# A change to a kernel

A Trainium2 kernel in raw Bass. Each change is traced through the code before it is run; then its result is given, and at the end why.

## The inputs

From the reference program:

~~~python
kernel_name = 'mk_lm_tower_d1_tok_ids512_r4_d8a1a0'
~~~

The reference program's inputs, by name, type and shape:

~~~text
x: int32 [2, 1024]
L0_tok_emb_table: float32 [50257, 128]
L0_tok_gate_table: float32 [50257, 1]
L0_tok_expert_w: float32 [5, 128, 128]
L0_tok_expert_b: float32 [5, 128]
L0_attn_A_log: float32 [2, 128, 16]
L0_attn_W_B: float32 [2, 128, 16]
L0_attn_b_B: float32 [2, 16]
L0_attn_W_C: float32 [2, 128, 16]
L0_attn_b_C: float32 [2, 16]
L0_attn_W_dt: float32 [2, 128, 128]
L0_attn_b_dt: float32 [2, 128]
L0_attn_D_skip: float32 [2, 128]
L0_attn_W_mix: float32 [2, 128, 128]
L0_attn_b_mix: float32 [2, 128]
L0_attn_ln_g: float32 [2, 128]
L0_attn_ln_b: float32 [2, 128]
L0_attn_W_dec: float32 [128, 128]
L0_attn_b_dec: float32 [128]
L0_ffn_Wr: float32 [128, 8]
L0_ffn_br: float32 [8]
L0_ffn_W1: float32 [8, 128, 512]
L0_ffn_b1: float32 [8, 512]
L0_ffn_W2: float32 [8, 512, 128]
L0_ffn_b2: float32 [8, 128]
~~~

## The kernel

This version passes the check below. Parts that the changes do not touch are left out, as marked.

~~~python
import concourse.bass as bass
from concourse import mybir
from contextlib import ExitStack
F32, BF16 = mybir.dt.float32, mybir.dt.bfloat16
I32, U32 = mybir.dt.int32, mybir.dt.uint32
ALU = mybir.AluOpType
ACT = mybir.ActivationFunctionType
AX = mybir.AxisListType
class Chain:
    def __init__(self, engine, semaphore):
        self.engine, self.semaphore, self.count = engine, semaphore, 0
    def mark(self, instruction):
        instruction.then_inc(self.semaphore, 1)
        self.count += 1
        return self.count
    def need(self, count):
        self.engine.wait_ge(self.semaphore, count)
    def link(self, instruction):
        self.need(self.mark(instruction))
def tower_kernel(nc, ids, emb_gate, tok_w, tok_b, A_log, W_B, b_B, W_C, b_C, W_dt, b_dt,
                 D_skip, W_mix, b_mix, ln_g, ln_b, W_dec, b_dec, Wr, br, W1, b1, W2, b2, out):
    P = 128
    VOCAB, D = emb_gate.shape[0], emb_gate.shape[1] - 1
    NT = ids.shape[1]
    T = NT * P
    NSEQ, L = 2, T // 2
    NL = A_log.shape[1]
    NS = A_log.shape[2]
    ET = tok_w.shape[1]
    NE = Wr.shape[1]
    FF = W1.shape[2]
    FC = FF // P
    TOPK = 2
    CAP = -(-5 * T * TOPK // (4 * NE))
    ROWS = NE * CAP
    ST = CAP // P
    HALF = 512
    TPG = HALF // D
    NG = NT // TPG
    NPH = NL * NSEQ
    GU = 4
    NQ = NS // GU
    EPS = 1e-5
    STEP = D // ET
    EXACT = float(2 ** 23)
    N_LOADS = 14
    assert ROWS % P == 0 and CAP % P == 0 and NS == 16
    x_rows = nc.dram_tensor("x_rows", [ROWS, D], F32, kind="Internal").ap()
    y_rows = nc.dram_tensor("y_rows", [ROWS, D], F32, kind="Internal").ap()
    c_dram = nc.dram_tensor("c_dram", [NPH, NS, L], F32, kind="Internal").ap()
    ctx = ExitStack()
    with ctx:
        def sb(name, shape, dt=F32):
            return ctx.enter_context(nc.sbuf_tensor(name, shape, dt))
        def sem(name):
            return ctx.enter_context(nc.semaphore(name))
        ident = sb("ident", [P, P])
        iota_d = sb("iota_d", [P, P])
        sel = sb("sel", [P, NS, P], BF16)
        tri = sb("tri", [P, P], BF16)
        ones_bf = sb("ones_bf", [P, P], BF16)
# ... lines 62 to 65 left out
        eps_col = sb("eps_col", [P, 1])
        one_col = sb("one_col", [P, 1])
        tokw = sb("tokw", [P, ET, D])
        tokb_rep = sb("tokb_rep", [ET * 8, D])
        tokb_sel = sb("tokb_sel", [ET * 8, 8, D])
        negA = sb("negA", [P, NL, NS])
        wbc = sb("wbc", [P, NL, P])
        bbc = sb("bbc", [P, NL])
        wdt = sb("wdt", [P, NL, D])
        wmix = sb("wmix", [P, NL, D])
        cols = sb("cols", [P, 5, NL])
# ... lines 77 to 87 left out
        gate_i = sb("gate_i", [P, NT], I32)
        ge = sb("ge", [P, NT, ET - 1])
        oh = sb("oh", [P, NT, ET])
        ohT = sb("ohT", [ET * 8, P])
        tok = sb("tok", [P, NT, D])
        stats = sb("stats", [P, NT, 6])
        mv = sb("mv", [P, NT, 2])
# ... lines 95 to 97 left out
        du = sb("du", [P, 2, L])
        bc = sb("bc", [P, L])
        rest = sb("rest", [96, L])
        part = sb("part", [96, L], BF16)
        split = [sb(f"split{i}", [96, L], BF16) for i in range(2)]
# ... lines 103 to 105 left out
        work = sb("work", [P, 2, L])
# ... lines 107 to 109 left out
        ps = ctx.enter_context(nc.psum_tensor("ps", [P, 8 * HALF], F32))
        def bank(i, n=1):
            return ps[:, i * HALF:(i + n) * HALF]
# ... lines 113 to 145 left out
        into = sb("into", [P, TOPK, NT], U32)
        outof = sb("outof", [P, TOPK, NT], U32)
        (ids_in, tok_in, weights_in, wbc_in, wbc_zero, idx_ready, consts_ready, zero_ready, zeroed, negA_ready,
         filled, ident_ready, tokb_ready, shift_ready,
         mean_ready, bmix_mean, folded, masked, xT_ready, xT_copied, oh_ready, ohT_ready, ohT_copied, bias_ready,
         bias_copied, y_tok_ready, combined, var_ready, rstd_ready, z_ready, zT_ready, hT_ready,
         dt_psum, dt_parts, dt_ready, bc_psum, bc_ready, c_stored, split_first, split_second, split_ready,
         b_ready, a_ready, u_done, scanned, g_ready, y_added, y_ready, gelu_done, mixed, squared, centred, var_psum,
         rstd_psum, z_psum, z_scaled, h_next, bdec_added, dec_psum, tok_done, var2_ready, rstd2_ready, z2_ready,
         z2T_ready, z2T_copied, logits_ready, shifted, exped, counted, pos_ready, idx_made, scattered,
         xeT_ready, xeT_copied, hid_psum, hid_ready, out_psum, out_copied, out_ready, out_stored,
         chain_dve, chain_pool, chain_act) = [sem(name) for name in """
            ids_in tok_in weights_in wbc_in wbc_zero idx_ready consts_ready zero_ready zeroed negA_ready
            filled ident_ready tokb_ready shift_ready
            mean_ready bmix_mean folded masked xT_ready xT_copied oh_ready ohT_ready ohT_copied bias_ready
            bias_copied y_tok_ready combined var_ready rstd_ready z_ready zT_ready hT_ready
            dt_psum dt_parts dt_ready bc_psum bc_ready c_stored split_first split_second split_ready
            b_ready a_ready u_done scanned g_ready y_added y_ready gelu_done mixed squared centred var_psum
            rstd_psum z_psum z_scaled h_next bdec_added dec_psum tok_done var2_ready rstd2_ready z2_ready
# ... lines 165 to 167 left out
        emb_in = [sem(f"emb_in{i}") for i in range(NSEQ)]
# ... lines 169 to 174 left out
        def halves(ap):
            return [ap[:, h * HALF:(h + 1) * HALF] for h in range(2)]
        def tokens(p):
            return slice((p % NSEQ) * L, (p % NSEQ + 1) * L)
        def h_in(p):
            return hT[p // NSEQ % 2][:, tokens(p)]
        def h_out(p):
            return hT[(p // NSEQ + 1) % 2][:, tokens(p)]
        def units_of(engine, pieces, pair):
            def behind(n):
                for piece in pieces.get(n, []) if isinstance(n, int) else []:
                    piece()
            for q in range(NQ):
                n0 = GU * q
                if any(n in pieces for n in range(n0, n0 + GU - 1)):
                    for i in range(0, GU, 2):
                        pair(n0 + i, q, i, behind)
                        behind(n0 + i + 1)
                else:
                    with engine.Fori(0, GU // 2) as k:
                        pair(2 * k + n0, q, 2 * k, behind)
                    behind(n0 + GU - 1)
        H_RING, A_RING, G_RING = GU, GU, GU
        HID_RING, OUT_RING = 2, 1
        Y_LAG = 2
        PE_POST = (2, 4)
        PE_PREP = (9, 11)
        ACT_POST = (3, 5, 8, 10)
        ACT_PREP = (13, 14, 15)
        DVE_POST = (6, 8)
        DVE_PREP = (11, 13)
        POOL_DT = 14
        def two_banks(p):
            return bank(4 + 2 * (p % 2), 2)
        @block.sync
        def _(sp):
            sp.dma_start(ids_sb[:, :], ids).then_inc(ids_in, 16)
            sp.dma_start(tokw[:, :, :], tok_w).then_inc(tok_in, 16)
            sp.dma_start(tokb_rep[:, :], tok_b).then_inc(tok_in, 16)
            loads = [(wmix[:, :, :], W_mix), (negA[:, :, :], A_log), (wdt[:, :, :], W_dt),
                     (wdec[:, :], W_dec), (wr[:, :], Wr), (b1_sb[:, :, :], b1),
                     (bdec_bc[:, :], b_dec.broadcast_to([P, D])), (br_bc[:, :], br.broadcast_to([P, NE])),
# ... lines 217 to 219 left out
            for dst, src in loads:
                sp.dma_start(dst, src).then_inc(weights_in, 16)
            sp.wait_ge(wbc_zero, 2)
            for i, (w, b) in enumerate(((W_B, b_B), (W_B, b_B), (W_B, b_B), (W_C, b_C))):
                sp.dma_start(wbc[:, :, 32 * i:32 * i + NS], w).then_inc(wbc_in, 16)
                sp.dma_start(bbc[32 * i:32 * i + NS, :], b).then_inc(wbc_in, 16)
            sp.wait_ge(zero_ready, 1)
            sp.dma_start(x_rows.rearrange("(p n) d -> p (n d)", p=P), zero).then_inc(zeroed, 16)
            for p in range(NPH):
                sp.wait_ge(bc_ready, 2 * (p + 1))
                sp.dma_start(c_dram[p, :, :], bc[96:96 + NS, :]).then_inc(c_stored, 16)
                sp.wait_ge(c_stored, 16 * (p + 1))
                if p == 0:
                    sp.wait_ge(hT_ready, NG)
                    sp.wait_ge(zeroed, 16)
                for q in range(NQ):
                    if p > 0:
                        sp.wait_ge(g_ready, H_RING + NS * (p - 1) + GU * (q + 1))
                    sp.dma_start(big[:, GU * q:GU * (q + 1), :],
                                 c_dram[p:p + 1, GU * q:GU * (q + 1), :].broadcast_to([P, GU, L]))\
# ... lines 240 to 243 left out
            def load_weights(e, i):
                sp.dma_start(w1b[i], w1_v[:, e, :]).then_inc(w_in[i], 16)
                sp.dma_start(w2b[i].rearrange("p c d -> p (c d)"), W2[:, e, :]).then_inc(w_in[i], 16)
            def load_rows(e, i):
                sp.dma_start(xb[i], rows_v[:, e, :, :]).then_inc(rows_in[i], 16)
            def store_rows(e, i):
                sp.wait_ge(out_copied, OUT_RING + e + 1)
                sp.dma_start(out_v[:, e, :, :], ob[i]).then_inc(rows_out[i], 16)
# ... lines 252 to 267 left out
            for h in range(NSEQ):
                sp.wait_ge(out_ready, NT // NSEQ * (h + 1))
                js = slice(h * NT // NSEQ, (h + 1) * NT // NSEQ)
                sp.dma_start(out[:, js, :], out_sb[:, js, :]).then_inc(out_stored, 16)
            sp.wait_ge(out_stored, 16 * NSEQ)
        @block.gpsimd
        def _(pool):
            v = nc.gpsimd
            own = Chain(pool, chain_pool)
            v.iota(iota_d[:, :], [[1, P]], 0, 0, allow_small_or_imprecise_dtypes=True)
            own.link(v.memset(ident[:, :], 0.0))
            v.affine_select(ident[:, :], ident[:, :], [[-1, P]], ALU.not_equal, 1.0, 0, 1).then_inc(ident_ready, 1)
            def gather(h):
                for j in range(h * NT // NSEQ, (h + 1) * NT // NSEQ):
                    v.indirect_dma_start(emb[:, j, :], None, emb_gate,
                                         bass.IndirectOffsetOnAxis(ap=idx[:, j:j + 1], axis=0)).then_inc(emb_in[h], 16)
            pool.wait_ge(idx_ready, 1)
            gather(0)
            pool.wait_ge(tok_in, 16 * 2)
            own.link(v.affine_select(tokb_sel[:, :, :], tokb_rep[:, None, :].broadcast_to([ET * 8, 8, D]),
                                     [[-ET, 8], [0, D]], ALU.is_ge, 0.0, 0, 1))
            v.affine_select(tokb_sel[:, :, :], tokb_sel[:, :, :],
                            [[ET, 8], [0, D]], ALU.is_ge, 0.0, ET - 1, -1).then_inc(tokb_ready, 1)
            gather(1)
            pool.wait_ge(filled, 1)
            for k in range(3):
                own.link(v.affine_select(sel[:, :, :], sel[:, :, :], [[-1, NS], [0, P]], ALU.not_equal, 1.0,
                                         -32 * k, 1))
            own.link(v.affine_select(tri[:, :], ones_bf[:, :], [[1, P]], ALU.is_gt, 0.0, 0, -1))
            v.iota(iota_e[:, :], [[1, NE]], 0, 0, allow_small_or_imprecise_dtypes=True)
            v.iota(iota_cap[:, :], [[CAP, NE]], 0, 0, allow_small_or_imprecise_dtypes=True).then_inc(consts_ready, 1)
            def step_size(p):
                pool.wait_ge(dt_parts, p + 1)
                own.link(v.tensor_tensor(dt[:, p % 2, :], work[:, 0, :], work[:, 1, :], ALU.add))
                v.tensor_tensor(du[:, p % 2, :], dt[:, p % 2, :], h_in(p), ALU.mult).then_inc(dt_ready, 1)
            pool.sem_inc(g_ready, H_RING)
            step_size(0)
            for p in range(NPH):
                def pair(n, q, i, behind):
                    pool.wait_ge(c_in[q], 16 * (p + 1))
                    for r in range(2):
                        u = NS * p + n + r
                        pool.wait_ge(scanned, A_RING + u + 1)
                        pool.wait_ge(y_added, u + 1)
                        v.tensor_tensor(g_ring[:, i + r, :], h_ring[:, i + r, :], big[:, n + r, :], ALU.mult)\
                            .then_inc(g_ready, 1)
                        if r == 0:
                            behind(n)
                units_of(pool, {POOL_DT: [lambda: step_size(p + 1)]} if p + 1 < NPH else {}, pair)
            pool.wait_ge(zeroed, 16)
            pool.wait_ge(idx_made, 2)
            for k in range(TOPK):
                for j in range(NT):
                    v.indirect_dma_start(x_rows, bass.IndirectOffsetOnAxis(ap=into[:, k, j:j + 1], axis=0),
                                         z[:, j, :], None, bounds_check=ROWS - 1, oob_is_err=False)\
                        .then_inc(scattered, 16)
            for i in range(2):
                pool.wait_ge(rows_out[i], 16 + 16 * NE // 2)
            for j in range(NT):
                for k in range(TOPK):
                    v.indirect_dma_start(picked[k][:, j, :], None, y_rows,
                                         bass.IndirectOffsetOnAxis(ap=outof[:, k, j:j + 1], axis=0))\
                        .then_inc(got[j // TPG], 16)
        @block.scalar
        def _(act):
# ... lines 333 to 338 left out
            def reciprocal_root(dst, var, tmp):
                own.link(v.activation(tmp, var, ACT.Ln, bias=eps_col[:, :]))
                return v.activation(dst, tmp, ACT.Exp, scale=-0.5)
            def copy_xT(g):
                act.wait_ge(xT_ready, g + 1)
                if g >= 2:
                    act.wait_ge(y_tok_ready, 2 * (g - 1))
                v.activation(xT[g % 2], bank(0), ACT.Copy).then_inc(xT_copied, 1)
            def normalise(g):
                js = slice(TPG * g, TPG * (g + 1))
                act.wait_ge(var_ready, g + 1)
                reciprocal_root(rstd[:, 0, js], mv[:, js, 1], rstd[:, 1, js]).then_inc(rstd_ready, 1)
                act.wait_ge(shift_ready, g + 1)
                for j in range(TPG * g, TPG * (g + 1)):
                    last = v.activation(z[:, j, :], tok[:, j, :], ACT.Identity, bias=rstd[:, 2, j:j + 1],
                                        scale=rstd[:, 0, j:j + 1])
                last.then_inc(z_ready, 1)
            def copy_hT(g):
                act.wait_ge(zT_ready, g + 1)
                v.activation(hT[0][:, HALF * g:HALF * (g + 1)], bank(7), ACT.Copy).then_inc(hT_ready, 1)
            copy_xT(0)
            for g in range(NG):
                if g % 2 == 0:
                    act.wait_ge(ohT_ready, g // 2 + 1)
                    v.activation(ohT[:, :], bank(7)[0:ET * 8, 0:P], ACT.Copy).then_inc(ohT_copied, 1)
                act.wait_ge(bias_ready, g + 1)
                v.activation(tok[:, TPG * g:TPG * (g + 1), :], bank(7).rearrange("p (q d) -> p q d", d=D), ACT.Copy)\
                    .then_inc(bias_copied, 1)
                if g > 0:
                    normalise(g - 1)
                if g + 1 < NG:
                    copy_xT(g + 1)
                if g > 0:
                    copy_hT(g - 1)
            normalise(NG - 1)
            copy_hT(NG - 1)
            def softplus_parts(p):
                l = p // NSEQ
                act.wait_ge(dt_psum, p + 1)
                own.link(v.activation(work[:, 0, :], two_banks(p), ACT.Abs, bias=cols[:, 0, l:l + 1]))
                v.activation(work[:, 1, :], two_banks(p), ACT.Relu, bias=cols[:, 0, l:l + 1]).then_inc(chain_act, 1)
                own.count += 1
                own.link(v.activation(work[:, 0, :], work[:, 0, :], ACT.Exp, scale=-1.0))
                v.activation(work[:, 0, :], work[:, 0, :], ACT.Ln, bias=one_col[:, :]).then_inc(dt_parts, 1)
            def b_and_c(p):
                l = p // NSEQ
                act.wait_ge(bc_psum, p + 1)
                if p > 0:
                    act.wait_ge(c_stored, 16 * p)
                    act.wait_ge(split_ready, p)
                v.activation(bc[:, :], two_banks(p), ACT.Identity, bias=bbc[:, l:l + 1]).then_inc(bc_ready, 1)
                v.activation(split[p % 2][:, :], two_banks(p)[0:96, :], ACT.Identity, bias=bbc[0:96, l:l + 1])\
                    .then_inc(bc_ready, 1)
            def second_part(p):
                act.wait_ge(split_first, p + 1)
                v.activation(part[:, :], rest[:, :], ACT.Copy).then_inc(split_second, 1)
            def gelu(p):
                act.wait_ge(y_ready, p + 1)
                v.activation(work[:, 0, :], two_banks(p), ACT.Gelu).then_inc(gelu_done, 1)
                v.preload_act_table_set("natural_log_exp_and_others")
            def centre(p):
                l = p // NSEQ
                act.wait_ge(mixed, p + 1)
                v.activation(work[:, 0, :], two_banks(p), ACT.Square, bias=cols[:, 2, l:l + 1]).then_inc(squared, 1)
                v.activation(work[:, 1, :], two_banks(p), ACT.Identity, bias=cols[:, 2, l:l + 1]).then_inc(centred, 1)
            def root(p):
                act.wait_ge(var_psum, p + 1)
                reciprocal_root(two_banks(p), two_banks(p), two_banks(p)).then_inc(rstd_psum, 1)
            def scale_norm(p):
                l = p // NSEQ
                act.wait_ge(z_psum, p + 1)
                v.activation(two_banks(p), two_banks(p), ACT.Identity, bias=cols[:, 4, l:l + 1], scale=cols[:, 3, l:l + 1])\
                    .then_inc(z_scaled, 1)
# ... lines 412 to 415 left out
                def pair(n, q, i, behind):
                    for r in range(2):
                        u = NS * p + n + r
                        act.wait_ge(scanned, u + 1)
                        nn = n + r
                        v.activation(a_ring[:, i + r, :], dt[:, p % 2, :], ACT.Exp,
                                     scale=negA[:, p // NSEQ, bass.ds(nn, 1)]).then_inc(a_ready, 1)
                        if r == 0:
                            behind(n)
# ... lines 425 to 438 left out
            for g in range(NG):
                js = slice(TPG * g, TPG * (g + 1))
                act.wait_ge(var2_ready, g + 1)
                reciprocal_root(rstd[:, 0, js], mv[:, js, 1], rstd[:, 1, js]).then_inc(rstd2_ready, 1)
                act.wait_ge(z2T_ready, g + 1)
                v.activation(work[:, g % 2, 0:HALF], bank(2 + g % 2), ACT.Copy).then_inc(z2T_copied, 1)
            act.wait_ge(shifted, 1)
            v.activation(pr[:, :, :], lg[:, :, :], ACT.Exp).then_inc(exped, 1)
            act.sem_inc(hid_ready, HID_RING)
            with act.Fori(0, NE) as e:
                for f in range(FC):
                    act.wait_ge(hid_psum, FC * e + f + 1)
                    v.activation(hid[:, f, :].rearrange("p (a b) -> p a b", a=2),
                                 bank(2 * (f % 2), 2).rearrange("p (a b) -> p a b", a=2)[:, :, 0:CAP // 2],
                                 ACT.Gelu, bias=b1_sb[:, e, f:f + 1]).then_inc(hid_ready, 1)
        @block.vector
        def _(dve):
# ... lines 456 to 462 left out
            own.link(v.tensor_tensor(idf[:, 0, :], idf[:, 0, :], idf[:, 1, :], ALU.add))
            own.link(v.tensor_scalar(idf[:, 0, :], idf[:, 0, :], 0.0, float(VOCAB - 1), ALU.max, ALU.min))
            v.tensor_copy(idx[:, :], idf[:, 0, :]).then_inc(idx_ready, 1)
            v.memset(wbc[:, :, :], 0.0).then_inc(wbc_zero, 1)
            v.memset(bbc[:, :], 0.0).then_inc(wbc_zero, 1)
            v.memset(zero, 0.0).then_inc(zero_ready, 1)
            v.memset(mean_w[:, :], 1.0 / D)
            v.memset(not_first[:, :, :], 1.0)
            v.memset(ones_bf[:, :], 1.0)
            own.link(v.memset(sel[:, :, :], 0.0))
            v.memset(not_first[:, :, 0:1], 0.0).then_inc(filled, 1)
            dve.wait_ge(weights_in, 16 * N_LOADS)
            dve.wait_ge(ident_ready, 1)
            own.link(v.tensor_reduce(idf[:, 0, 0:NL], wmix[:, :, :], AX.X, ALU.add))
            own.link(v.tensor_scalar(idf[:, 0, 0:NL], idf[:, 0, 0:NL], 1.0 / D, None, ALU.mult))
            for l in range(NL):
                own.link(v.tensor_scalar(wmix[:, l, :], wmix[:, l, :], idf[:, 0, l:l + 1], None, ALU.subtract))
                own.link(v.tensor_scalar(dskip[:, l, :], ident[:, :], cols[:, 1, l:l + 1], None, ALU.mult))
            dve.wait_ge(bmix_mean, 1)
            v.tensor_tensor(cols[:, 2, :], cols[:, 2, :], bank(0)[:, 0:NL], ALU.subtract).then_inc(mean_ready, 1)
            def gates(h):
                js = slice(h * NT // NSEQ, (h + 1) * NT // NSEQ)
                n = NT // NSEQ
                g, c, fl, ab, fr = [gate[:, i, js] for i in range(5)]
                raw = emb[:, js, D]
                dve.wait_ge(emb_in[h], 16 * n)
                own.link(v.tensor_scalar(g, raw, float(D), None, ALU.mult))
                own.link(v.tensor_scalar(c, g, 1e9, None, ALU.mult))
                own.link(v.tensor_scalar(c, c, -EXACT, EXACT, ALU.max, ALU.min))
                own.link(v.tensor_copy(gate_i[:, js], c))
                own.link(v.tensor_copy(fl, gate_i[:, js]))
                own.link(v.tensor_tensor(ab, fl, c, ALU.is_gt))
                own.link(v.tensor_tensor(fl, fl, ab, ALU.subtract))
                own.link(v.tensor_tensor(fr, c, fl, ALU.subtract))
                own.link(v.tensor_scalar(fr, fr, 1e-9, None, ALU.mult))
                for k in range(1, ET):
                    own.link(v.tensor_scalar(ge[:, js, k - 1], g, float(k * STEP - 1), None, ALU.is_gt))
                own.link(v.tensor_scalar(oh[:, js, 0], ge[:, js, 0], -1.0, 1.0, ALU.mult, ALU.add))
                for k in range(1, ET - 1):
                    own.link(v.tensor_tensor(oh[:, js, k], ge[:, js, k - 1], ge[:, js, k], ALU.subtract))
                v.tensor_copy(oh[:, js, ET - 1], ge[:, js, ET - 2]).then_inc(oh_ready, 1)
                dve.wait_ge(oh_ready, h + 1)
            def mask(g):
                if g > 0:
                    dve.wait_ge(masked, g)
                if g >= 2:
                    dve.wait_ge(xT_ready, g - 1)
                for q in range(TPG):
                    j = TPG * g + q
                    n = own.mark(v.tensor_scalar(mk[:, q, :], iota_d[:, :], gate[:, 0, j:j + 1],
                                                 gate[:, 4, j:j + 1], ALU.is_lt, ALU.add))
                own.need(n)
                for q in range(TPG):
                    last = v.tensor_tensor(xm[g % 2][:, q, :], emb[:, TPG * g + q, 0:D], mk[:, q, :], ALU.mult)
                last.then_inc(masked, 1)
            def normalise(g, ready):
                dve.wait_ge(ready, g + 1)
                for j in range(TPG * g, TPG * (g + 1)):
                    last = v.tensor_scalar(z[:, j, :], tok[:, j, :], mv[:, j, 0:1], rstd[:, 0, j:j + 1],
                                           ALU.subtract, ALU.mult)
                return last
            def moments(g):
                for j in range(TPG * g, TPG * (g + 1)):
                    n = own.mark(v.bn_stats(stats[:, j, :], tok[:, j, :]))
                own.need(n)
                for j in range(TPG * g, TPG * (g + 1)):
                    last = v.bn_aggr(mv[:, j, :], stats[:, j, :])
                return last
            def combine(g, pr_):
                dve.wait_ge(y_tok_ready, 2 * g + pr_ + 1)
                b0 = 1 + 3 * pr_
                done = [0, 0]
                for e in range(ET):
                    for r in range(2):
                        j = TPG * g + 2 * pr_ + r
                        y = bank(b0 + r)[:, e * D:(e + 1) * D] if e < 4 else bank(b0 + 2)[:, r * D:(r + 1) * D]
                        if e:
                            own.need(done[r])
                        ins = v.scalar_tensor_tensor(tok[:, j, :], y, oh[:, j, e:e + 1], tok[:, j, :],
                                                     ALU.mult, ALU.add)
                        if e == ET - 1 and r == 1:
                            ins.then_inc(combined, 1)
                        else:
                            done[r] = own.mark(ins)
                own.need(done[0])
                dve.wait_ge(combined, 2 * g + pr_ + 1)
            def shift(g):
                dve.wait_ge(rstd_ready, g + 1)
                js = slice(TPG * g, TPG * (g + 1))
                v.scalar_tensor_tensor(rstd[:, 2, js], mv[:, js, 0], -1.0, rstd[:, 0, js], ALU.mult, ALU.mult)\
                    .then_inc(shift_ready, 1)
            gates(0)
            mask(0)
            mask(1)
            for g in range(NG):
                dve.wait_ge(bias_copied, g + 1)
                combine(g, 0)
                if g > 0:
                    shift(g - 1)
                combine(g, 1)
                moments(g).then_inc(var_ready, 1)
                if g == 0:
                    gates(1)
                if g + 2 < NG:
                    mask(g + 2)
            shift(NG - 1)
            def first_rest(p):
                dve.wait_ge(bc_ready, 2 * (p + 1))
                v.tensor_tensor(rest[:, :], bc[0:96, :], split[p % 2][:, :], ALU.subtract).then_inc(split_first, 1)
            def second_rest(p):
                dve.wait_ge(split_second, p + 1)
                v.tensor_copy(split[p % 2][32:64, :], part[32:64, :])
                own.link(v.tensor_tensor(rest[:, :], rest[:, :], part[:, :], ALU.subtract))
                v.tensor_copy(split[p % 2][64:96, :], rest[64:96, :]).then_inc(split_ready, 1)
            def normed(p):
                dve.wait_ge(rstd_psum, p + 1)
                v.tensor_tensor(two_banks(p), work[:, 1, :], two_banks(p), ALU.mult).then_inc(z_psum, 1)
            def residual(p):
                dve.wait_ge(z_scaled, p + 1)
                v.tensor_tensor(h_out(p), two_banks(p), h_in(p), ALU.add).then_inc(h_next, 1)
            dve.sem_inc(scanned, A_RING)
            first_rest(0)
            second_rest(0)
            for p in range(NPH):
                def pair(n, q, i, behind):
                    for r in range(2):
                        u = NS * p + n + r
                        dve.wait_ge(b_ready, u + 1)
                        v.tensor_tensor(bank(2 * r, 2), du[:, p % 2, :], bank(2 * r, 2), ALU.mult).then_inc(u_done, 1)
                    for r in range(2):
                        u = NS * p + n + r
                        dve.wait_ge(u_done, u + 1)
                        dve.wait_ge(a_ready, u + 1)
                        dve.wait_ge(g_ready, u + 1)
                        v.tensor_tensor_scan(h_ring[:, i + r, :], a_ring[:, i + r, :], bank(2 * r, 2), 0.0,
                                             ALU.mult, ALU.add).then_inc(scanned, 1)
                        if r == 0:
                            behind(n)
                dve.wait_ge(dt_ready, p + 1)
                pieces = {}
                if p > 0:
# ... lines 604 to 678 left out
            def rows_next(e, i):
                dve.wait_ge(xeT_ready, e + 1)
                v.tensor_copy(xeT[i], bank(4, 2)[:, 0:CAP]).then_inc(xeT_copied, 1)
            def output(e, i):
                dve.wait_ge(out_psum, e + 1)
                dve.wait_ge(rows_out[i], 8 * (e - i) + 16)
                v.tensor_tensor(ob[i], bank(6, 2)[:, 0:CAP].rearrange("p (t d) -> p t d", d=D),
                                b2_bc[:, bass.ds(e, 1), :].broadcast_to([P, ST, D]), ALU.add).then_inc(out_copied, 1)
# ... lines 687 to 694 left out
            for g in range(NG):
                dve.wait_ge(got[g], 16 * TOPK * TPG)
                for k in range(TOPK):
                    for j in range(TPG * g, TPG * (g + 1)):
# ... lines 699 to 702 left out
                        else:
                            ins.then_inc(out_ready, 1)
                    own.need(n)
        @block.tensor
        def _(pe):
            v = nc.tensor
            def mm(out_ap, lhsT, rhs, start=True, stop=True):
                return v.matmul(out_ap, lhsT, rhs, start=start, stop=stop)
            def wide(out_ap, lhsT, rhs, start=True, stop=True):
                for o, r in zip(halves(out_ap), halves(rhs)):
                    last = mm(o, lhsT, r, start, stop)
                return last
            pe.wait_ge(weights_in, 16 * N_LOADS)
            pe.wait_ge(filled, 1)
            mm(bank(0)[:, 0:NL], mean_w[:, :], cols[:, 2, :]).then_inc(bmix_mean, 1)
            def transpose_x(g):
                pe.wait_ge(masked, g + 1)
                if g > 0:
                    pe.wait_ge(xT_copied, g)
                for q in range(TPG):
                    last = v.transpose(bank(0)[:, q * P:(q + 1) * P], xm[g % 2][:, q, :], ident[:, :])
                last.then_inc(xT_ready, 1)
            def biases(g):
                if g == 1:
                    pe.wait_ge(bias_copied, 1)
                elif g > 1:
                    pe.wait_ge(hT_ready, g - 1)
                if g % 2 == 0:
                    pe.wait_ge(oh_ready, g // 2 + 1)
                    js = slice(8 * (g // 2), 8 * (g // 2) + 8)
                    v.transpose(bank(7)[0:ET * 8, 0:P], oh[:, js, :].rearrange("p j e -> p (j e)"), ident[:, :])\
                        .then_inc(ohT_ready, 1)
                    pe.wait_ge(ohT_copied, g // 2 + 1)
                mm(bank(7), ohT[:, :], tokb_sel[:, TPG * (g % 2):TPG * (g % 2 + 1), :].rearrange("p j d -> p (j d)"))\
                    .then_inc(bias_ready, 1)
            def all_experts(g):
                pe.wait_ge(xT_copied, g + 1)
                for pr_ in range(2):
                    if g > 0:
                        pe.wait_ge(combined, 2 * (g - 1) + pr_ + 1)
                    b0 = 1 + 3 * pr_
                    for r in range(2):
                        x_ = xT[g % 2][:, (2 * pr_ + r) * P:(2 * pr_ + r + 1) * P]
                        mm(bank(b0 + r), x_, tokw[:, 0:4, :].rearrange("p e d -> p (e d)"))
                        last = mm(bank(b0 + 2)[:, r * D:(r + 1) * D], x_, tokw[:, 4, :])
                    last.then_inc(y_tok_ready, 1)
            def transpose_z(g):
                pe.wait_ge(z_ready, g + 1)
                pe.wait_ge(bias_copied, min(g + 2, NG))
                if g == NG - 1:
                    pe.wait_ge(hT_ready, g)
                for q in range(TPG):
                    last = v.transpose(bank(7)[:, q * P:(q + 1) * P], z[:, TPG * g + q, :], ident[:, :])
                last.then_inc(zT_ready, 1)
            pe.wait_ge(mean_ready, 1)
            pe.wait_ge(ident_ready, 1)
            pe.wait_ge(tokb_ready, 1)
            transpose_x(0)
            for g in range(NG):
                biases(g)
                all_experts(g)
                if g + 1 < NG:
                    transpose_x(g + 1)
                if g > 0:
                    transpose_z(g - 1)
            transpose_z(NG - 1)
            def project_dt(p):
                pe.wait_ge(bc_ready, 2 * (p + 1))
                wide(two_banks(p), wdt[:, p // NSEQ, :], h_in(p)).then_inc(dt_psum, 1)
            def project_bc(p):
                if p >= NSEQ:
                    pe.wait_ge(h_next, p - NSEQ + 1)
                wide(two_banks(p), wbc[:, p // NSEQ, :], h_in(p)).then_inc(bc_psum, 1)
            def spread_b(p, n, r):
                pe.wait_ge(scanned, NS * p + n + 3)
                for h in range(2):
                    last = mm(bank(2 * r + h), sel[0:96, n, :], split[p % 2][:, h * HALF:(h + 1) * HALF])
                last.then_inc(b_ready, 1)
            def add_y(p, n):
                if n == 0:
                    pe.wait_ge(dt_parts, p + 1)
                    wide(two_banks(p), dskip[:, p // NSEQ, :], h_in(p), True, False)
                pe.wait_ge(g_ready, H_RING + NS * p + n + 1)
                wide(two_banks(p), ident[:, :], g_ring[:, n % GU, :], False, n == NS - 1).then_inc(y_added, 1)
                if n == NS - 1:
                    pe.wait_ge(y_added, G_RING + NS * (p + 1))
                    pe.sem_inc(y_ready, 1)
            def mix(p):
                pe.wait_ge(gelu_done, p + 1)
                wide(two_banks(p), wmix[:, p // NSEQ, :], work[:, 0, :]).then_inc(mixed, 1)
            def variance(p):
                pe.wait_ge(squared, p + 1)
                pe.wait_ge(centred, p + 1)
                wide(two_banks(p), mean_w[:, :], work[:, 0, :]).then_inc(var_psum, 1)
# ... lines 797 to 851 left out
            def rows_in_(e, i):
                pe.wait_ge(rows_in[i], 8 * (e - i) + 16)
                for t in range(ST):
                    last = v.transpose(bank(4, 2)[:, t * P:(t + 1) * P], xb[i][:, t, :], ident[:, :])
                last.then_inc(xeT_ready, 1)
            def hidden(e, i):
                pe.wait_ge(xeT_copied, e + 1)
                pe.wait_ge(w_in[i], 16 * (e - i) + 32)
                for f in range(FC):
                    pe.wait_ge(hid_ready, FC * e + f + 1)
                    for h in range(2):
                        last = mm(bank(2 * (f % 2) + h)[:, 0:CAP // 2], w1b[i][:, f * P:(f + 1) * P],
                                  xeT[i][:, h * CAP // 2:(h + 1) * CAP // 2])
                    last.then_inc(hid_psum, 1)
            def outputs(e, i):
                pe.wait_ge(hid_ready, FC * e + FC + HID_RING)
                pe.wait_ge(out_copied, e + 1)
                for t in range(ST):
                    for f in range(FC):
                        last = mm(bank(6, 2)[:, t * D:(t + 1) * D], hid[:, f, t * P:(t + 1) * P], w2b[i][:, f, :],
                                  f == 0, f == FC - 1)
                last.then_inc(out_psum, 1)
# ... lines 874 to 885 left out
def kernel(x, L0_tok_emb_table, L0_tok_gate_table, L0_tok_expert_w, L0_tok_expert_b, L0_attn_A_log, L0_attn_W_B,
# ... lines 887 to 894 left out
    B, S = n(x).shape
    E, D, F = n(L0_ffn_W1).shape
    feature_first = lambda a: n(a).swapaxes(0, 1)
    arrays = {
        "ids": n(x).reshape(-1, 128).T, "emb_gate": np.concatenate([n(L0_tok_emb_table), n(L0_tok_gate_table)], axis=1),
        "tok_w": n(L0_tok_expert_w).transpose(2, 0, 1),
        "tok_b": np.tile(n(L0_tok_expert_b), (8, 1)),
        "A_log": feature_first(L0_attn_A_log), "W_B": feature_first(L0_attn_W_B), "b_B": n(L0_attn_b_B).T,
        "W_C": feature_first(L0_attn_W_C), "b_C": n(L0_attn_b_C).T, "W_dt": feature_first(L0_attn_W_dt),
        "b_dt": n(L0_attn_b_dt).T, "D_skip": n(L0_attn_D_skip).T, "W_mix": feature_first(L0_attn_W_mix),
# ... lines 905 to 913 left out
    args = [nc.dram_tensor("in_" + k, a.shape, my.dt.from_np(a.dtype), kind="ExternalInput").ap()
            for k, a in arrays.items()]
    out = nc.dram_tensor("out", [128, B * S // 128, D], my.dt.float32, kind="ExternalOutput").ap()
# ... lines 917 to 921 left out
~~~

## The check

Each version is built for the chip and then run in the instruction-level simulator with its race detector on. The run must end, and the outputs must be finite and agree with the reference within bounds. A version can fail by a data race, a semaphore race, a deadlock, NaN or inf, wrong values, a read of memory that it has not written, or a refusal by the build. The simulator fills memory that was never written with NaN and refuses most reads of bytes that still belong to an earlier tile.

## Change 1, to the kernel above

~~~diff
--- before.py
+++ after.py
@@ -66,8 +66,6 @@
         eps_col = sb("eps_col", [P, 1])
         one_col = sb("one_col", [P, 1])
         tokw = sb("tokw", [P, ET, D])
-        tokb_rep = sb("tokb_rep", [ET * 8, D])
-        tokb_sel = sb("tokb_sel", [ET * 8, 8, D])
         negA = sb("negA", [P, NL, NS])
         wbc = sb("wbc", [P, NL, P])
         bbc = sb("bbc", [P, NL])
@@ -88,7 +86,6 @@
         gate_i = sb("gate_i", [P, NT], I32)
         ge = sb("ge", [P, NT, ET - 1])
         oh = sb("oh", [P, NT, ET])
-        ohT = sb("ohT", [ET * 8, P])
         tok = sb("tok", [P, NT, D])
         stats = sb("stats", [P, NT, 6])
         mv = sb("mv", [P, NT, 2])
@@ -146,9 +143,9 @@
         into = sb("into", [P, TOPK, NT], U32)
         outof = sb("outof", [P, TOPK, NT], U32)
         (ids_in, tok_in, weights_in, wbc_in, wbc_zero, idx_ready, consts_ready, zero_ready, zeroed, negA_ready,
-         filled, ident_ready, tokb_ready, shift_ready,
-         mean_ready, bmix_mean, folded, masked, xT_ready, xT_copied, oh_ready, ohT_ready, ohT_copied, bias_ready,
-         bias_copied, y_tok_ready, combined, var_ready, rstd_ready, z_ready, zT_ready, hT_ready,
+         filled, ident_ready, sel_ready, biases_zero, shift_ready,
+         mean_ready, bmix_mean, folded, masked, xT_ready, xT_copied, biases_in, biases_ready,
+         y_tok_ready, combined, var_ready, rstd_ready, z_ready, zT_ready, hT_ready,
          dt_psum, dt_parts, dt_ready, bc_psum, bc_ready, c_stored, split_first, split_second, split_ready,
          b_ready, a_ready, u_done, scanned, g_ready, y_added, y_ready, gelu_done, mixed, squared, centred, var_psum,
          rstd_psum, z_psum, z_scaled, h_next, bdec_added, dec_psum, tok_done, var2_ready, rstd2_ready, z2_ready,
@@ -156,9 +153,9 @@
          xeT_ready, xeT_copied, hid_psum, hid_ready, out_psum, out_copied, out_ready, out_stored,
          chain_dve, chain_pool, chain_act) = [sem(name) for name in """
             ids_in tok_in weights_in wbc_in wbc_zero idx_ready consts_ready zero_ready zeroed negA_ready
-            filled ident_ready tokb_ready shift_ready
-            mean_ready bmix_mean folded masked xT_ready xT_copied oh_ready ohT_ready ohT_copied bias_ready
-            bias_copied y_tok_ready combined var_ready rstd_ready z_ready zT_ready hT_ready
+            filled ident_ready sel_ready biases_zero shift_ready
+            mean_ready bmix_mean folded masked xT_ready xT_copied biases_in biases_ready
+            y_tok_ready combined var_ready rstd_ready z_ready zT_ready hT_ready
             dt_psum dt_parts dt_ready bc_psum bc_ready c_stored split_first split_second split_ready
             b_ready a_ready u_done scanned g_ready y_added y_ready gelu_done mixed squared centred var_psum
             rstd_psum z_psum z_scaled h_next bdec_added dec_psum tok_done var2_ready rstd2_ready z2_ready
@@ -180,6 +177,8 @@
             return hT[p // NSEQ % 2][:, tokens(p)]
         def h_out(p):
             return hT[(p // NSEQ + 1) % 2][:, tokens(p)]
+        def dt_banks(p):
+            return two_banks(p if p else 1)
         def units_of(engine, pieces, pair):
             def behind(n):
                 for piece in pieces.get(n, []) if isinstance(n, int) else []:
@@ -210,7 +209,9 @@
         def _(sp):
             sp.dma_start(ids_sb[:, :], ids).then_inc(ids_in, 16)
             sp.dma_start(tokw[:, :, :], tok_w).then_inc(tok_in, 16)
-            sp.dma_start(tokb_rep[:, :], tok_b).then_inc(tok_in, 16)
+            sp.wait_ge(biases_zero, 1)
+            for i in range(3):
+                sp.dma_start(bc[32 * i:32 * i + 1, 0:ET * D], tok_b).then_inc(biases_in, 16)
             loads = [(wmix[:, :, :], W_mix), (negA[:, :, :], A_log), (wdt[:, :, :], W_dt),
                      (wdec[:, :], W_dec), (wr[:, :], Wr), (b1_sb[:, :, :], b1),
                      (bdec_bc[:, :], b_dec.broadcast_to([P, D])), (br_bc[:, :], br.broadcast_to([P, NE])),
@@ -224,6 +225,7 @@
                 sp.dma_start(wbc[:, :, 32 * i:32 * i + NS], w).then_inc(wbc_in, 16)
                 sp.dma_start(bbc[32 * i:32 * i + NS, :], b).then_inc(wbc_in, 16)
             sp.wait_ge(zero_ready, 1)
+            sp.wait_ge(emb_in[1], 16 * NT // NSEQ)
             sp.dma_start(x_rows.rearrange("(p n) d -> p (n d)", p=P), zero).then_inc(zeroed, 16)
             for p in range(NPH):
                 sp.wait_ge(bc_ready, 2 * (p + 1))
@@ -281,19 +283,19 @@
                 for j in range(h * NT // NSEQ, (h + 1) * NT // NSEQ):
                     v.indirect_dma_start(emb[:, j, :], None, emb_gate,
                                          bass.IndirectOffsetOnAxis(ap=idx[:, j:j + 1], axis=0)).then_inc(emb_in[h], 16)
+            def select_rows(k):
+                return v.affine_select(sel[:, :, :], sel[:, :, :], [[-1, NS], [0, P]], ALU.not_equal, 1.0, -32 * k, 1)
+            pool.wait_ge(filled, 1)
+            own.link(select_rows(0))
             pool.wait_ge(idx_ready, 1)
             gather(0)
-            pool.wait_ge(tok_in, 16 * 2)
-            own.link(v.affine_select(tokb_sel[:, :, :], tokb_rep[:, None, :].broadcast_to([ET * 8, 8, D]),
-                                     [[-ET, 8], [0, D]], ALU.is_ge, 0.0, 0, 1))
-            v.affine_select(tokb_sel[:, :, :], tokb_sel[:, :, :],
-                            [[ET, 8], [0, D]], ALU.is_ge, 0.0, ET - 1, -1).then_inc(tokb_ready, 1)
+            for k in range(1, 3):
+                last = select_rows(k)
+                if k == 1:
+                    own.link(last)
+            last.then_inc(sel_ready, 1)
             gather(1)
-            pool.wait_ge(filled, 1)
-            for k in range(3):
-                own.link(v.affine_select(sel[:, :, :], sel[:, :, :], [[-1, NS], [0, P]], ALU.not_equal, 1.0,
-                                         -32 * k, 1))
-            own.link(v.affine_select(tri[:, :], ones_bf[:, :], [[1, P]], ALU.is_gt, 0.0, 0, -1))
+            v.affine_select(tri[:, :], ones_bf[:, :], [[1, P]], ALU.is_gt, 0.0, 0, -1)
             v.iota(iota_e[:, :], [[1, NE]], 0, 0, allow_small_or_imprecise_dtypes=True)
             v.iota(iota_cap[:, :], [[CAP, NE]], 0, 0, allow_small_or_imprecise_dtypes=True).then_inc(consts_ready, 1)
             def step_size(p):
@@ -301,7 +303,6 @@
                 own.link(v.tensor_tensor(dt[:, p % 2, :], work[:, 0, :], work[:, 1, :], ALU.add))
                 v.tensor_tensor(du[:, p % 2, :], dt[:, p % 2, :], h_in(p), ALU.mult).then_inc(dt_ready, 1)
             pool.sem_inc(g_ready, H_RING)
-            step_size(0)
             for p in range(NPH):
                 def pair(n, q, i, behind):
                     pool.wait_ge(c_in[q], 16 * (p + 1))
@@ -358,25 +359,18 @@
                 v.activation(hT[0][:, HALF * g:HALF * (g + 1)], bank(7), ACT.Copy).then_inc(hT_ready, 1)
             copy_xT(0)
             for g in range(NG):
-                if g % 2 == 0:
-                    act.wait_ge(ohT_ready, g // 2 + 1)
-                    v.activation(ohT[:, :], bank(7)[0:ET * 8, 0:P], ACT.Copy).then_inc(ohT_copied, 1)
-                act.wait_ge(bias_ready, g + 1)
-                v.activation(tok[:, TPG * g:TPG * (g + 1), :], bank(7).rearrange("p (q d) -> p q d", d=D), ACT.Copy)\
-                    .then_inc(bias_copied, 1)
-                if g > 0:
-                    normalise(g - 1)
                 if g + 1 < NG:
                     copy_xT(g + 1)
                 if g > 0:
+                    normalise(g - 1)
                     copy_hT(g - 1)
             normalise(NG - 1)
             copy_hT(NG - 1)
             def softplus_parts(p):
                 l = p // NSEQ
                 act.wait_ge(dt_psum, p + 1)
-                own.link(v.activation(work[:, 0, :], two_banks(p), ACT.Abs, bias=cols[:, 0, l:l + 1]))
-                v.activation(work[:, 1, :], two_banks(p), ACT.Relu, bias=cols[:, 0, l:l + 1]).then_inc(chain_act, 1)
+                own.link(v.activation(work[:, 0, :], dt_banks(p), ACT.Abs, bias=cols[:, 0, l:l + 1]))
+                v.activation(work[:, 1, :], dt_banks(p), ACT.Relu, bias=cols[:, 0, l:l + 1]).then_inc(chain_act, 1)
                 own.count += 1
                 own.link(v.activation(work[:, 0, :], work[:, 0, :], ACT.Exp, scale=-1.0))
                 v.activation(work[:, 0, :], work[:, 0, :], ACT.Ln, bias=one_col[:, :]).then_inc(dt_parts, 1)
@@ -445,6 +439,7 @@
             act.wait_ge(shifted, 1)
             v.activation(pr[:, :, :], lg[:, :, :], ACT.Exp).then_inc(exped, 1)
             act.sem_inc(hid_ready, HID_RING)
+            v.preload_act_table_set("gelu_and_others")
             with act.Fori(0, NE) as e:
                 for f in range(FC):
                     act.wait_ge(hid_psum, FC * e + f + 1)
@@ -463,6 +458,7 @@
             own.link(v.tensor_tensor(idf[:, 0, :], idf[:, 0, :], idf[:, 1, :], ALU.add))
             own.link(v.tensor_scalar(idf[:, 0, :], idf[:, 0, :], 0.0, float(VOCAB - 1), ALU.max, ALU.min))
             v.tensor_copy(idx[:, :], idf[:, 0, :]).then_inc(idx_ready, 1)
+            v.memset(bc[0:96, 0:ET * D], 0.0).then_inc(biases_zero, 1)
             v.memset(wbc[:, :, :], 0.0).then_inc(wbc_zero, 1)
             v.memset(bbc[:, :], 0.0).then_inc(wbc_zero, 1)
             v.memset(zero, 0.0).then_inc(zero_ready, 1)
@@ -471,6 +467,14 @@
             v.memset(ones_bf[:, :], 1.0)
             own.link(v.memset(sel[:, :, :], 0.0))
             v.memset(not_first[:, :, 0:1], 0.0).then_inc(filled, 1)
+            bias, first, left, second = bc[0:96, 0:ET * D], split[1][:, 0:ET * D], rest[:, 0:ET * D], part[:, 0:ET * D]
+            dve.wait_ge(biases_in, 16 * 3)
+            own.link(v.tensor_copy(first, bias))
+            own.link(v.tensor_tensor(left, bias, first, ALU.subtract))
+            own.link(v.tensor_copy(second, left))
+            own.link(v.tensor_tensor(left, left, second, ALU.subtract))
+            v.tensor_copy(first[32:64, :], second[32:64, :])
+            v.tensor_copy(first[64:96, :], left[64:96, :]).then_inc(biases_ready, 1)
             dve.wait_ge(weights_in, 16 * N_LOADS)
             dve.wait_ge(ident_ready, 1)
             own.link(v.tensor_reduce(idf[:, 0, 0:NL], wmix[:, :, :], AX.X, ALU.add))
@@ -500,8 +504,7 @@
                 own.link(v.tensor_scalar(oh[:, js, 0], ge[:, js, 0], -1.0, 1.0, ALU.mult, ALU.add))
                 for k in range(1, ET - 1):
                     own.link(v.tensor_tensor(oh[:, js, k], ge[:, js, k - 1], ge[:, js, k], ALU.subtract))
-                v.tensor_copy(oh[:, js, ET - 1], ge[:, js, ET - 2]).then_inc(oh_ready, 1)
-                dve.wait_ge(oh_ready, h + 1)
+                own.link(v.tensor_copy(oh[:, js, ET - 1], ge[:, js, ET - 2]))
             def mask(g):
                 if g > 0:
                     dve.wait_ge(masked, g)
@@ -538,8 +541,11 @@
                         y = bank(b0 + r)[:, e * D:(e + 1) * D] if e < 4 else bank(b0 + 2)[:, r * D:(r + 1) * D]
                         if e:
                             own.need(done[r])
-                        ins = v.scalar_tensor_tensor(tok[:, j, :], y, oh[:, j, e:e + 1], tok[:, j, :],
-                                                     ALU.mult, ALU.add)
+                        if e == 0:
+                            ins = v.tensor_scalar(tok[:, j, :], y, oh[:, j, 0:1], None, ALU.mult)
+                        else:
+                            ins = v.scalar_tensor_tensor(tok[:, j, :], y, oh[:, j, e:e + 1], tok[:, j, :],
+                                                         ALU.mult, ALU.add)
                         if e == ET - 1 and r == 1:
                             ins.then_inc(combined, 1)
                         else:
@@ -555,16 +561,18 @@
             mask(0)
             mask(1)
             for g in range(NG):
-                dve.wait_ge(bias_copied, g + 1)
                 combine(g, 0)
-                if g > 0:
+                if g == NG - 1:
                     shift(g - 1)
                 combine(g, 1)
                 moments(g).then_inc(var_ready, 1)
                 if g == 0:
                     gates(1)
+                    shift(0)
                 if g + 2 < NG:
                     mask(g + 2)
+                if g == 1:
+                    shift(1)
             shift(NG - 1)
             def first_rest(p):
                 dve.wait_ge(bc_ready, 2 * (p + 1))
@@ -583,6 +591,9 @@
             dve.sem_inc(scanned, A_RING)
             first_rest(0)
             second_rest(0)
+            dve.wait_ge(dt_parts, 1)
+            own.link(v.tensor_tensor(dt[:, 0, :], work[:, 0, :], work[:, 1, :], ALU.add))
+            v.tensor_tensor(du[:, 0, :], dt[:, 0, :], h_in(0), ALU.mult).then_inc(dt_ready, 1)
             for p in range(NPH):
                 def pair(n, q, i, behind):
                     for r in range(2):
@@ -722,19 +733,6 @@
                 for q in range(TPG):
                     last = v.transpose(bank(0)[:, q * P:(q + 1) * P], xm[g % 2][:, q, :], ident[:, :])
                 last.then_inc(xT_ready, 1)
-            def biases(g):
-                if g == 1:
-                    pe.wait_ge(bias_copied, 1)
-                elif g > 1:
-                    pe.wait_ge(hT_ready, g - 1)
-                if g % 2 == 0:
-                    pe.wait_ge(oh_ready, g // 2 + 1)
-                    js = slice(8 * (g // 2), 8 * (g // 2) + 8)
-                    v.transpose(bank(7)[0:ET * 8, 0:P], oh[:, js, :].rearrange("p j e -> p (j e)"), ident[:, :])\
-                        .then_inc(ohT_ready, 1)
-                    pe.wait_ge(ohT_copied, g // 2 + 1)
-                mm(bank(7), ohT[:, :], tokb_sel[:, TPG * (g % 2):TPG * (g % 2 + 1), :].rearrange("p j d -> p (j d)"))\
-                    .then_inc(bias_ready, 1)
             def all_experts(g):
                 pe.wait_ge(xT_copied, g + 1)
                 for pr_ in range(2):
@@ -743,23 +741,24 @@
                     b0 = 1 + 3 * pr_
                     for r in range(2):
                         x_ = xT[g % 2][:, (2 * pr_ + r) * P:(2 * pr_ + r + 1) * P]
-                        mm(bank(b0 + r), x_, tokw[:, 0:4, :].rearrange("p e d -> p (e d)"))
-                        last = mm(bank(b0 + 2)[:, r * D:(r + 1) * D], x_, tokw[:, 4, :])
+                        for out_, es in ((bank(b0 + r), slice(0, 4)), (bank(b0 + 2)[:, r * D:(r + 1) * D], slice(4, 5))):
+                            mm(out_, sel[0:96, 0, :], split[1][:, es.start * D:es.stop * D], True, False)
+                            last = mm(out_, x_, tokw[:, es, :].rearrange("p e d -> p (e d)"), False, True)
                     last.then_inc(y_tok_ready, 1)
             def transpose_z(g):
                 pe.wait_ge(z_ready, g + 1)
-                pe.wait_ge(bias_copied, min(g + 2, NG))
-                if g == NG - 1:
+                if g > 0:
                     pe.wait_ge(hT_ready, g)
                 for q in range(TPG):
                     last = v.transpose(bank(7)[:, q * P:(q + 1) * P], z[:, TPG * g + q, :], ident[:, :])
                 last.then_inc(zT_ready, 1)
             pe.wait_ge(mean_ready, 1)
             pe.wait_ge(ident_ready, 1)
-            pe.wait_ge(tokb_ready, 1)
+            pe.wait_ge(sel_ready, 1)
+            pe.wait_ge(biases_ready, 1)
+            pe.wait_ge(tok_in, 16)
             transpose_x(0)
             for g in range(NG):
-                biases(g)
                 all_experts(g)
                 if g + 1 < NG:
                     transpose_x(g + 1)
@@ -767,8 +766,9 @@
                     transpose_z(g - 1)
             transpose_z(NG - 1)
             def project_dt(p):
-                pe.wait_ge(bc_ready, 2 * (p + 1))
-                wide(two_banks(p), wdt[:, p // NSEQ, :], h_in(p)).then_inc(dt_psum, 1)
+                if p > 0:
+                    pe.wait_ge(bc_ready, 2 * (p + 1))
+                wide(dt_banks(p), wdt[:, p // NSEQ, :], h_in(p)).then_inc(dt_psum, 1)
             def project_bc(p):
                 if p >= NSEQ:
                     pe.wait_ge(h_next, p - NSEQ + 1)
@@ -898,7 +898,7 @@
     arrays = {
         "ids": n(x).reshape(-1, 128).T, "emb_gate": np.concatenate([n(L0_tok_emb_table), n(L0_tok_gate_table)], axis=1),
         "tok_w": n(L0_tok_expert_w).transpose(2, 0, 1),
-        "tok_b": np.tile(n(L0_tok_expert_b), (8, 1)),
+        "tok_b": n(L0_tok_expert_b).reshape(1, -1),
         "A_log": feature_first(L0_attn_A_log), "W_B": feature_first(L0_attn_W_B), "b_B": n(L0_attn_b_B).T,
         "W_C": feature_first(L0_attn_W_C), "b_C": n(L0_attn_b_C).T, "W_dt": feature_first(L0_attn_W_dt),
         "b_dt": n(L0_attn_b_dt).T, "D_skip": n(L0_attn_D_skip).T, "W_mix": feature_first(L0_attn_W_mix),
~~~

### Trace

1. The diff, in order.
- Buffers `tokb_rep`, `tokb_sel` and `ohT` go. Semaphores `tokb_ready`, `oh_ready`, `ohT_ready`, `ohT_copied`, `bias_ready` and `bias_copied` go; `sel_ready`, `biases_zero`, `biases_in` and `biases_ready` come.
- `dt_banks(p)` is added: banks 6-7 for p=0, `two_banks(p)` otherwise.
- Sync: three loads of `tok_b` into rows 0, 32, 64 of `bc`, after `biases_zero`; a new wait on `emb_in[1]` before `zero` is stored.
- Pool: `sel` is built before and between the gathers, `tri` loses its link, `step_size(0)` goes.
- Scalar: the bias copies go; `copy_xT(g + 1)` now stands before `normalise(g - 1)`; softplus reads `dt_banks`; a Gelu table preload is added.
- Vector: memset of `bc`, three-way bf16 split into `split[1]`, `combine` starts with a multiply, `shift` calls move, `dt` and `du` for p=0.
- Tensor: `biases` goes, a bias matmul opens each expert group, the waits of `transpose_z` and `project_dt` change.
- Host: `tok_b` becomes one row.

2. Sizes. `two_banks(p)` holds 1024 fp32 columns and is the operand paired with `[P, L]` buffers, so L = 1024, T = 2048, NT = 16. `ident`, a [128, 128] tile, multiplies feature rows and `mask` pairs `iota_d` with `emb[..., 0:D]`, so D = 128, TPG = 4, NG = 4. The expert slices 0:4 and 4 give ET = 5, so `ET * D` = 640, within L. Buffers shrink, so no space sum is due.

3. Bias data. Does every byte have a writer before its read? Vector's `v.memset(bc[0:96, 0:ET * D], 0.0).then_inc(biases_zero, 1)` covers 96 rows; sync waits for 1, then sends three DMAs of 16 each. Vector waits `biases_in` at 48, the full total, so every load has landed. The split goes bf16 `first`, remainder `left`, bf16 `second`, remainder again, each linked; rows 32-63 then take `second` and rows 64-95 take `left`. The last copy raises `biases_ready`, and the tensor queue waits for it. The uncredited copy before it is on the same strict-FIFO queue. Data closed.

4. Selection. `sel[p, n, :]` becomes 1 where p - n - 32k = 0, so `sel[0:96, 0, :]` picks rows 0, 32, 64. The matmul sums the three parts into every output partition. `sel` is zeroed before `filled`; the pool waits `filled`, links k=0 and k=1, and k=2 raises `sel_ready`, awaited by the tensor queue. In bank `b0 + 2`, the r=1 group opens with `start=True` only after r=0 has closed. By the Trainium skill's PSUM page this clears bits and not data, so r=0's sums survive. Its columns are disjoint. Closed.

5. Start-up waits. Can sync stall on `emb_in[1]`? `gather(1)` makes 8 DMAs, 128 counts, and the wait is 16 * 16 // 2 = 128. The pool needs `filled` and `idx_ready`, both raised by vector before its `biases_in` wait, and `tok_b` is issued before this point. No cycle here. `tok_in` now totals 16 and the tensor queue waits 16.

6. The moved calls in the token loop. Does each order still run? Scalar, traced by hand:
- before the loop: `copy_xT(0)`;
- g=0: `copy_xT(1)`;
- g=1: `copy_xT(2)`, then `normalise(0)`, `copy_hT(0)`.

Vector:
- before the loop: `gates(0)`, `mask(0)`, `mask(1)`;
- g=0: `combine(0, 0)`, `combine(0, 1)`, `moments(0)`, `gates(1)`, `shift(0)`, then `mask(2)`.

Tensor:
- `transpose_x(0)`, `all_experts(0)`, `transpose_x(1)`, `all_experts(1)`, `transpose_x(2)`, `transpose_z(0)`.

7. Counts at vector's g=0. `mask(0)` and `mask(1)` leave `masked` = 2. The tensor queue transposes groups 0 and 1, so `xT_ready` = 2; scalar copies both, so `xT_copied` = 2. `all_experts(0)` leaves `y_tok_ready` = 2, and `combine` and `moments(0)` follow, giving `combined` = 2 and `var_ready` = 1. `all_experts(1)` also proceeds and brings `y_tok_ready` to 4. Vector then reaches `shift(0)`: `dve.wait_ge(rstd_ready, g + 1)`, that is 1.

8. Who raises `rstd_ready` to 1? Only `normalise(0)` on scalar, through `reciprocal_root(...).then_inc(rstd_ready, 1)`. Ahead of it in that queue is `copy_xT(2)`, with `act.wait_ge(xT_ready, g + 1)` = 3. The third `xT_ready` comes from `transpose_x(2)`, whose first line is `pe.wait_ge(masked, g + 1)` = 3. The third `masked` comes from `mask(2)`. That call, `if g + 2 < NG: mask(g + 2)`, stands after `shift(0)` on vector.

9. Can any queue pass its wait? Scalar holds at `xT_ready` 2 < 3, tensor at `masked` 2 < 3, vector at `rstd_ready` 0 < 1. Each queue runs its waits in program order, and the Trainium skill gives scalar and vector as strict FIFO, so neither can reach past. Pool and sync raise none of the three in printed lines. In the version before, scalar ran `normalise(g - 1)` ahead of `copy_xT(g + 1)` and vector called `shift(0)` at g=1, after `mask(2)`; both moves together close the ring. At g=1 the new order has `mask(3)` before `shift(1)`, so that trip would be sound, but it is never reached.

10. Remaining places. `dt` and `du` for p=0 on vector follow `dt_parts` 1 and are linked; the pool's later `dt_ready` increments lie behind scans that need the first one. `project_dt(0)` writes bank 7, last read by `copy_hT(3)`; its order depends on a `hT_ready` wait in left-out lines 797 to 851, so that stays open. `add_y` waits `dt_parts` before `two_banks(1)` can be reused. All of this is downstream of the stall.

11. Weighing. The three-queue ring of step 8 is met on every schedule, early in the token stage, and ranks above the possible bank 7 conflict, which lies later. The forecast is a hang: vector in `shift(0)`, scalar in `copy_xT(2)`, tensor in `transpose_x(2)`.

Verdict before the run: it deadlocks (chance of passing: 3 in 100).

### Result

The version deadlocked.

~~~text
DeadlockException: Deadlock detected!
simulate(): machine quiescent with 6 timeline(s) still parked — deadlock:
  Core 0: ACT waits for PE, PE waits for DVE, DVE waits for ACT.
  The program has branches, so an instruction said to be still to come may never run.
  Core 0: ACT is stuck at I-1231 (EventSemaphore, just before kernel.py:347): xT_ready (Sem119) is 2 and must be >= 3. PE I-3104 (Matmult, kernel.py:734) would add 1, but comes 4 instructions after I-3100, where PE is stuck; 1 more instruction would add to it.
  Core 0: PE is stuck at I-3100 (EventSemaphore, just before kernel.py:734): masked (Sem118) is 2 and must be >= 3. DVE I-2021 (TensorTensor, kernel.py:519) would add 1, but comes 9 instructions after I-2010, where DVE is stuck; 1 more instruction would add to it.
  Core 0: DVE is stuck at I-2010 (TensorScalarPtr, kernel.py:558): rstd_ready (Sem126) is 0 and must be >= 1. ACT I-1236 (Activation, kernel.py:342) would add 1, but comes 3 instructions after I-1231, where ACT is stuck; 3 more instructions would add to it.
  Core 0: PL is stuck at I-3937 (FusedRegOps, just before kernel.py:313): c_in0 (Sem183) is 0 and must be >= 16. SP I-89 (DMACopy, kernel.py:240) would add 16, but comes 2 instructions after I-85, where SP is stuck; 3 more instructions would add to it.
  Core 0: SP is stuck at I-85 (DMACopy, kernel.py:232): bc_ready (Sem134) is 0 and must be >= 2. ACT I-1281 (Activation, kernel.py:383) would add 1, but comes 32 instructions after I-1231, where ACT is stuck; 7 more instructions would add to it.
~~~

## Trying a fix

Step 8 found this ring: ACT stuck at `xT_ready` 2 of 3, PE at `masked` 2 of 3, DVE at `rstd_ready` 0 of 1. PL and SP wait downstream. `mask(2)` must precede `shift(0)`, as `mask(3)` already precedes `shift(1)`; this keeps scalar's new early copies.

~~~diff
--- before.py
+++ after.py
@@ -569,9 +569,8 @@
                 if g == 0:
                     gates(1)
-                    shift(0)
                 if g + 2 < NG:
                     mask(g + 2)
-                if g == 1:
-                    shift(1)
+                if g < 2:
+                    shift(g)
             shift(NG - 1)
             def first_rest(p):
~~~

`mask(2)` needs only `gates(1)`, `masked` 2 and `xT_ready` 1, all available. It releases `transpose_x(2)`, `copy_xT(2)` and `normalise(0)`; the next trip runs likewise through `mask(3)`, and `shift(2)` waits on nothing behind it. Counts and buffers stay unchanged. The remaining risk is a fault the stall hid, chiefly bank 7 between `copy_hT(3)` and `project_dt(0)`, whose ordering rests on left-out lines. Chance of passing: 80 in 100.

The patched version passed the check.

The pass confirms that the ring is open and that the bank 7 doubt brought no finding in this simulation; it was not run on a chip. The patch cures the fault. It gives up part of the change: vector's `shift(0)` no longer comes before `mask(2)`, though it still comes before `combine(1, 0)`, and scalar's early copies stay. Scalar's order, named in step 9, is another place to mend.

## Why change 1 failed

The rule is in the code: a queue executes its waits in program order, so a wait placed ahead of an increment that another queue needs holds that increment back too. Before the change, vector's `mask(2)` ahead of `shift(0)` and scalar's `normalise(0)` ahead of `copy_xT(2)` each kept the ring open.

By the code a chip would hang too, since these waits can never be met. The Trainium skill's page on hangs lists unsatisfiable waits as a cause.

The trace in hindsight. The forecast was right, by the right cause. Steps 8 and 9 decided it, and they hold.

Step 10 rests on left-out lines in two places: the order of `project_dt(0)` after `copy_hT(3)`, which it left open, and the reuse of `two_banks(1)`, since the printed `add_y(0, n)` itself writes `two_banks(0)`. Step 10 also calls both `dt` and `du` linked: only the write of `dt` is, by `own.link`. The write of `du` raises `dt_ready`, and vector waits on that before it reads `du`.

The patched version keeps those lines unchanged and passed with the race detector on, so the simulator found no conflict over bank 7. That settles nothing about the chip.

To carry over. When a change reorders calls on queues that wait on each other, directly or through other queues, follow each wait back to its increment with all the new orders in place, for the first trips and for any later trip whose order differs.
